# A change to a kernel

A Trainium2 kernel in raw Bass. Each change is traced through the code before it is run; then its result is given, and at the end why.

## The inputs

The reference program's inputs, by name, type and shape:

~~~text
x: float32 [8, 112, 512]
ctx_2048: float32 [8, 375, 512]
mask_BxS2_bf1: bool [8, 375]
L0_xattn_Wq: float32 [512, 512]
L0_xattn_Wk: float32 [512, 512]
L0_xattn_Wv: float32 [512, 512]
L0_xattn_Wo: float32 [512, 512]
L0_xattn_ln_gamma: float32 [512]
L0_xattn_ln_beta: float32 [512]
L0_xattn_gate: float32 [1]
~~~

## The kernel

This version passes the check below. Parts that the changes do not touch are left out, as marked.

~~~python
from contextlib import ExitStack
import concourse.bass as bass
from concourse import mybir
F32 = mybir.dt.float32
F32R = mybir.dt.float32r
U8 = mybir.dt.uint8
ALU = mybir.AluOpType
ACT = mybir.ActivationFunctionType
AX = mybir.AxisListType
HEADS = 16
PER_QUAD = 4
EPS = 1e-5
MASKED = 2.0 ** 127 * 1.5
LEAST_MAX = -(2.0 ** 126)
DMA = 16
def build(nc, x, xT, ctx_in, mask4, wqT, wkT, wvT, woT, gamma, beta, gate, masks_dram, out):
    B, T, D = x.shape
    S = ctx_in.shape[1]
    C = 3
    P = S // C
    KB = D // 128
    HD = D // HEADS
    Q = HEADS // PER_QUAD
    SCALE = float(HD) ** -0.5
    LOOPS = (B - 4) // 2
    PACKED = 3 * HD + 1
    SE = S + S % 2
    assert P * C == S and Q == KB and PER_QUAD * HD == 128 and B % 2 == 0 and B >= 6 and (C + 1) * T <= 512
    with ExitStack() as stack:
        def sb(name, shape, dt=F32):
            return stack.enter_context(nc.sbuf_tensor(name, shape, dt))
        def sem(name):
            return stack.enter_context(nc.semaphore(name))
        ident = sb("ident", [128, 128])
        raw = sb("raw", [128, 2, KB, D])
        wk_hi, wk_lo = sb("wk_hi", [128, KB, D], F32R), sb("wk_lo", [128, KB, D], F32R)
        wv_hi, wv_lo = sb("wv_hi", [128, KB, D], F32R), sb("wv_lo", [128, KB, D], F32R)
        wq_hi, wq_lo = sb("wq_hi", [128, KB, D], F32R), sb("wq_lo", [128, KB, D], F32R)
        wo_hi, wo_lo = sb("wo_hi", [128, KB, D], F32R), sb("wo_lo", [128, KB, D], F32R)
        gam = sb("gam", [128, KB])
# ... lines 41 to 48 stand in the diff
        neg_mean = sb("neg_mean", [P, C])
# ... lines 50 to 55 stand in the diff
        xt_hi, xt_lo = sb("xt_hi", [128, KB, 2 * T], F32R), sb("xt_lo", [128, KB, 2 * T], F32R)
        q_hi, q_lo = sb("q_hi", [128, Q, 2 * T], F32R), sb("q_lo", [128, Q, 2 * T], F32R)
        k_hi, k_lo = sb("k_hi", [128, 2, S], F32R), sb("k_lo", [128, 2, S], F32R)
        kp = sb("kp", [128, HEADS, SE], F32R)
        qp = sb("qp", [128, HEADS, T], F32R)
        v = sb("v", [P, 2, C, D])
        z_first = v[:, 1, :, :]
        probs = sb("probs", [128, 2, PER_QUAD, S])
        probs_t = sb("probs_t", [P, PER_QUAD, C, T])
        row_max = sb("row_max", [T, 2, PER_QUAD])
        nbias = sb("nbias", [T, 2, PER_QUAD])
        row_sum = sb("row_sum", [T, 2, PER_QUAD])
        row_inv = sb("row_inv", [T, 2, PER_QUAD])
        ot_hi = sb("ot_hi", [128, 2, Q, T], F32R)
        ot_lo = sb("ot_lo", [128, 2, Q, T], F32R)
        rows = sb("rows", [T, D])
        mask_u8 = rows[0:B, :].bitcast(U8)[:, 0:PER_QUAD * S]
        ps_s = stack.enter_context(nc.psum_tensor("ps_s", [128, PER_QUAD, 512], F32))
        ps_t = stack.enter_context(nc.psum_tensor("ps_t", [128, 2, 512], F32))
        ps = stack.enter_context(nc.psum_tensor("ps", [128, 2, 512], F32))
        ps_o = ps_t[:, 0, C * T:C * T + T]
        ctx_loaded, xt_loaded, x_loaded = sem("ctx_loaded"), sem("xt_loaded"), sem("x_loaded")
        ctx1_loaded = sem("ctx1_loaded")
        small_loaded, mask_loaded = sem("small_loaded"), sem("mask_loaded")
        raw_loaded = [sem(f"raw_loaded{i}") for i in range(2)]
        mask_stored = sem("mask_stored")
        k_packed = [sem(f"k_packed{q}") for q in range(Q)]
# ... lines 83 to 101 stand in the diff
            return 2 * j + 1
        def even_slot(j):
            return 2 * j + 2
        block = stack.enter_context(nc.Block())
        @block.sync
        def _(sp):
            def load_ctx(b):
                sp.dma_start(z[:, :, :], ctx_in[b].rearrange("(p c) d -> p c d", c=C)).then_inc(ctx_loaded, DMA)
            def load_xt(p):
                sp.dma_start(xt[:, :, :], xT[p].rearrange("(k p) t -> p k t", p=128)).then_inc(xt_loaded, DMA)
            def load_weight(i, w):
                sp.dma_start(raw[:, i, :, :], w.rearrange("(k p) n -> p k n", p=128)).then_inc(raw_loaded[i], DMA)
            def pack_q(q, par):
                for lines, src in ((0, q_hi), (1, q_hi), (2, q_lo)):
                    sp.dma_start(qp[lines * HD:(lines + 1) * HD, PER_QUAD * q:PER_QUAD * (q + 1), :].bitcast(F32),
                                 src[:, q, par * T:(par + 1) * T].bitcast(F32)).then_inc(q_packed[q], DMA)
            def pack_k(q, b):
                for lines, src in ((0, k_hi), (1, k_lo), (2, k_hi)):
                    sp.dma_start(kp[lines * HD:(lines + 1) * HD, PER_QUAD * q:PER_QUAD * (q + 1), 0:S].bitcast(F32),
                                 src[:, q % 2, :].bitcast(F32)).then_inc(k_packed[q], DMA)
                sp.dma_start(kp[3 * HD:3 * HD + 1, PER_QUAD * q:PER_QUAD * (q + 1), 0:S].bitcast(F32),
                             masks_dram[b].rearrange("(o g s) -> o g s", o=1, g=PER_QUAD)).then_inc(k_packed[q], DMA)
            def next_q(b, q, par_next, pair_next):
                count = fixed(sp, 4 * b + q + 1)
                sp.wait_ge(mask_stored, DMA)
                sp.wait_ge(s_done, count)
                count = fixed(sp, 4 * pair_next + q + 1)
# ... lines 129 to 131 left out
            def next_k(b, q):
                count = fixed(sp, 4 * (b - 1) + q + 1)
                sp.wait_ge(mask_stored, DMA)
                sp.wait_ge(s_done, count)
                count = fixed(sp, 4 * b + q + 1)
# ... lines 137 to 139 left out
            def slot(b, par_next, pair_next, first=False, last=False, xt_pair=None, load_ahead=True):
                if not first:
                    next_k(b, 3)
                else:
                    sp.wait_ge(kl_ready, 4)
                    pack_k(3, 0)
                if xt_pair is not None:
                    count = fixed(sp, xt_pair - 1)
                    sp.wait_ge(mask_stored, DMA)
                    sp.wait_ge(xl_ready, count)
                    load_xt(xt_pair)
                if not last:
                    next_q(b, 0, par_next, pair_next)
                if not first:
                    count = fixed(sp, b)
                    sp.wait_ge(mask_stored, DMA)
                    sp.wait_ge(y_ready, count)
                    sp.dma_start(out[b - 1], rows[:, :]).then_inc(out_stored, DMA)
                if not last:
                    next_q(b, 1, par_next, pair_next)
                    next_k(b + 1, 0)
                    next_q(b, 2, par_next, pair_next)
                if not first:
                    count = fixed(sp, DMA * b)
                    sp.wait_ge(mask_stored, DMA)
                    sp.wait_ge(out_stored, count)
                sp.dma_start(rows[:, :], x[b]).then_inc(x_loaded, DMA)
                if not last:
                    next_k(b + 1, 1)
                    next_q(b, 3, par_next, pair_next)
                    if load_ahead:
                        count = fixed(sp, 4 * (b + 3))
                        sp.wait_ge(mask_stored, DMA)
# ... lines 173 to 183 stand in the diff
            sp.wait_ge(wl_ready, KB)
            load_weight(0, wvT)
# ... lines 186 to 206 stand in the diff
                slot(even_slot(j), 1, j + 1)
            slot(B - 3, 0, LOOPS + 1, load_ahead=False)
            slot(B - 2, 1, LOOPS + 1, load_ahead=False)
            slot(B - 1, 0, 0, last=True)
            sp.wait_ge(y_ready, B)
            sp.dma_start(out[B - 1], rows[:, :]).then_inc(out_stored, DMA)
            sp.wait_ge(out_stored, DMA * B)
        @block.tensor
        def _(pe):
            def part3(dst, lhs, rhs, first, last):
                nc.tensor.matmul(dst, lhs[0], rhs[0], start=first, stop=False)
                nc.tensor.matmul(dst, lhs[0], rhs[1], start=False, stop=False)
                return nc.tensor.matmul(dst, lhs[1], rhs[0], start=False, stop=last)
            def project_k(q, par, bank, ks=range(KB)):
                for k in ks:
                    cols = slice(128 * q, 128 * (q + 1))
                    mm = part3(ps[:, bank, 0:SE], (wk_hi[:, k, cols], wk_lo[:, k, cols]),
                               (zt_hi[:, par, k, :], zt_lo[:, par, k, :]), k == 0, k == KB - 1)
                if ks[-1] == KB - 1:
                    mm.then_inc(k_done, 1)
            def project_v(c, par, bank, ks=range(KB)):
                for k in ks:
                    keys = slice(P * c, P * (c + 1))
                    mm = part3(ps[0:P, bank, 0:D], (zt_hi[:, par, k, keys], zt_lo[:, par, k, keys]),
                               (wv_hi[:, k, :], wv_lo[:, k, :]), k == 0, k == KB - 1)
                if ks[-1] == KB - 1:
                    mm.then_inc(v_done, 1)
            def project_q(q, bank, ks=range(KB)):
                for k in ks:
                    cols = slice(128 * q, 128 * (q + 1))
                    mm = part3(ps[:, bank, 0:2 * T], (wq_hi[:, k, cols], wq_lo[:, k, cols]),
                               (xt_hi[:, k, :], xt_lo[:, k, :]), k == 0, k == KB - 1)
                if ks[-1] == KB - 1:
                    mm.then_inc(q_done, 1)
            def project_out(par, bank, ks=range(KB)):
                for k in ks:
                    mm = part3(ps[0:T, bank, 0:D], (ot_hi[:, par, k, :], ot_lo[:, par, k, :]),
                               (wo_hi[:, k, :], wo_lo[:, k, :]), k == 0, k == KB - 1)
                if ks[-1] == KB - 1:
                    mm.then_inc(y_done, 1)
            def transpose_z(k, dst, src=z):
                for c in range(C):
# ... lines 249 to 260 stand in the diff
                for g in range(PER_QUAD):
                    if not first:
                        pe.wait_ge(exp_ready, 4 * (4 * b + q - 1) + g + 1)
                    h = PER_QUAD * q + g
                    mm = nc.tensor.matmul(ps_s[0:T, g, 0:SE], qp[0:PACKED, h, :], kp[0:PACKED, h, :],
                                          start=True, stop=True)
                mm.then_inc(s_done, 1)
            def transpose_p(n, par, g):
                for c in range(C):
                    mm = nc.tensor.transpose(ps_t[0:P, g % 2, T * c:T * (c + 1)],
                                             probs[0:T, par, g, P * c:P * (c + 1)], ident[0:T, 0:T])
                mm.then_inc(t_done, 1)
            def transpose_first(n, par, first=False):
                pe.wait_ge(p_ready, 4 * n + 1)
                if not first:
                    pe.wait_ge(pt_ready, 4 * n - 1)
                    pe.wait_ge(ol_ready, n)
# ... lines 278 to 289 left out
            def times_v(b, q, par):
                n = 4 * b + q
                pe.wait_ge(pt_ready, 4 * n + 4)
                for c in range(C):
                    for g in range(PER_QUAD):
                        h = PER_QUAD * q + g
                        mm = nc.tensor.matmul(ps_o[HD * g:HD * (g + 1), :], v[:, par, c, HD * h:HD * (h + 1)],
                                              probs_t[:, g, c, :], start=(c == 0), stop=(c == C - 1))
                mm.then_inc(o_done, 1)
            def slot(b, par, first=False, last=False, with_z=True):
                with_q = par == 1 and not last
                with_z = with_z and not last
# ... lines 302 to 310 stand in the diff
                if not first:
                    transpose_second(n - 1, 1)
                project_v(1, par, 0, [1, 2, 3])
                if not first:
                    times_v(b - 1, 3, 1 - par)
                pe.wait_ge(v_ready, 3 * b + 1)
                project_v(2, par, 1, [0, 1])
                project_v(2, par, 1, [2, 3])
                pe.wait_ge(v_ready, 3 * b + 2)
                project_k(3, par, 0)
# ... lines 321 to 327 left out
                if not first:
                    pe.wait_ge(ol_ready, n)
                    if with_z:
                        pe.wait_ge(kl_ready, 4 * b + 4)
                    else:
                        pe.wait_ge(v_ready, 3 * b + 3)
                    project_out(1 - par, other, [0, 1])
                pe.wait_ge(v_ready, 3 * b + 3)
                times_v(b, 0, par)
# ... lines 337 to 349 stand in the diff
                if not last:
                    if with_q:
                        pe.wait_ge(ql_ready, q_count(b) + 1)
                    elif with_z and not first:
# ... lines 354 to 359 stand in the diff
                    project_k(0, 1 - par, 0, [1, 2, 3])
                times_v(b, 1, par)
                if with_q:
# ... lines 363 to 369 stand in the diff
                        pe.wait_ge(kl_ready, 4 * (b + 1) + 1)
                    else:
                        pe.wait_ge(y_ready, b)
                    project_k(1, 1 - par, other, [0])
                if not last:
                    project_k(1, 1 - par, other, [1, 2, 3])
                scores(b, 3)
                transpose_first(n + 2, 0)
                if with_q:
                    if with_z:
# ... lines 380 to 386 stand in the diff
                    pe.wait_ge(kl_ready, 4 * (b + 1) + 2)
# ... lines 388 to 399 stand in the diff
                        pe.wait_ge(kl_ready, 4 * (b + 1) + 2)
                    else:
                        pe.wait_ge(kl_ready, 4 * (b + 1) + 1)
# ... lines 403 to 409 stand in the diff
                    project_v(0, 1 - par, 1, [1, 2, 3])
                else:
                    times_v(b, 2, par)
            def q_count(b):
                return 2 * (b + 1)
            pe.wait_ge(xl0_ready, 1)
            for k in range(KB):
                pe.wait_ge(wl_ready, k + 1)
                project_q(0, 0, [k])
            pe.wait_ge(ident_ready, 1)
            pe.wait_ge(consts_ready, 4)
            pe.wait_ge(z_ready, 1)
            transpose_z(0, ps_s[:, 0, :])
            transpose_z(1, ps_s[:, 1, :])
            project_q(1, 1)
            transpose_z(2, ps_s[:, 2, :])
# ... lines 426 to 457 stand in the diff
                slot(even_slot(j), 0)
            xt_count = lambda b: (b - 1) // 2 + 1
            slot(B - 3, 1)
            slot(B - 2, 0, with_z=False)
            slot(B - 1, 1, last=True)
            n = 4 * B - 1
            transpose_first(n, 1)
            pe.wait_ge(kl_ready, 4 * B)
            project_out(1, 0, [0, 1])
            transpose_second(n, 1)
            project_out(1, 0, [2])
            times_v(B - 1, 3, 1)
            pe.wait_ge(ol_ready, n + 1)
# ... lines 471 to 492 stand in the diff
            def exps(n, par, heads):
                for g in heads:
                    if g == 0:
                        act.wait_ge(nbias_ready, n + 1)
                    nc.scalar.activation(probs[0:T, par, g, :], ps_s[0:T, g, 0:S], ACT.Exp,
                                         bias=nbias[:, par, g:g + 1], scale=SCALE,
                                         accum_out=row_sum[:, par, g:g + 1]).then_inc(exp_ready, 1)
            def copy_pt(n, heads):
                for g in heads:
                    act.wait_ge(t_done, 4 * n + g + 1)
                    nc.scalar.activation(probs_t[:, g, :, :].rearrange("p c t -> p (c t)"),
                                         ps_t[0:P, g % 2, 0:C * T], ACT.Copy).then_inc(pt_ready, 1)
            def slot(b, par, first=False, last=False, with_z=True):
                n = 4 * b
                with_q = par == 1 and not last
                with_z = with_z and not last
                if not first:
# ... lines 510 to 514 left out
                if not first:
                    high_o(n - 1, 1 - par, 3)
                copy_v(b, par, 2, 1)
# ... lines 518 to 528 stand in the diff
                    next_q(b, 1, 1)
                copy_pt(n + 1, [0, 1, 2, 3])
                exps(n + 2, 0, [0])
                if not last:
# ... lines 533 to 539 stand in the diff
                high_o(n + 1, par, 1)
                if not last:
# ... lines 542 to 554 stand in the diff
                else:
                    exps(n + 3, 1, [1])
                    if not last:
# ... lines 558 to 597 stand in the diff
                slot(even_slot(j), 0)
            slot(B - 3, 1)
            slot(B - 2, 0, with_z=False)
            slot(B - 1, 1, last=True)
            n = 4 * B - 1
            copy_pt(n, [0, 1, 2, 3])
# ... lines 604 to 622 stand in the diff
                dve.wait_ge(max_ready, n + 1)
                nc.vector.tensor_scalar(nbias[:, par, :], row_max[:, par, :], LEAST_MAX, -SCALE, ALU.max,
                                        ALU.mult).then_inc(nbias_ready, 1)
# ... lines 626 to 628 left out
            def ln_statistics(b, src=z):
                for c in range(C):
                    nc.vector.bn_stats(stats[:, c, :], src[:, c, :]).then_inc(stats_ready, 1)
                count = fixed(dve, C * (b + 1))
                dve.wait_ge(ctx_loaded, DMA)
                dve.wait_ge(stats_ready, count)
                for c in range(C):
                    nc.vector.bn_aggr(mv[:, c, :], stats[:, c, :]).then_inc(mv_ready, 1)
                dve.wait_ge(mv_ready, C * (b + 1))
                nc.vector.tensor_scalar(neg_mean[:, :], mv[:, :, 0], -1.0, None, ALU.mult).then_inc(ln_stats, 1)
                nc.vector.tensor_scalar(var_eps[:, :], mv[:, :, 1], EPS, None, ALU.add).then_inc(ln_stats, 1)
# ... lines 640 to 646 stand in the diff
                with_z = with_z and not last
                base = 2 * (b + 1)
                maxima(n, 0)
                if with_z:
                    if first:
                        dve.wait_ge(z_ready, 2)
                    dve.wait_ge(ctx_loaded, DMA * (b + 2))
                    ln_statistics(b + 2)
                inverses(n, 0)
                if not first:
                    low_o(n - 1, 1 - par, 3)
# ... lines 658 to 669 stand in the diff
                    low_q(base, 1, 1)
                maxima(n + 2, 0)
                if not last:
                    low_k(b + 1, 0, 0)
                inverses(n + 2, 0)
# ... lines 675 to 741 stand in the diff
                slot(even_slot(j), 0)
            slot(B - 3, 1)
            slot(B - 2, 0, with_z=False)
            slot(B - 1, 1, last=True)
            n = 4 * B - 1
            low_o(n, 1, 3)
            residual(B - 1, 0)
        @block.gpsimd
        def _(pool):
            def normalise(b, src=z):
                pool.wait_ge(ln_stats, 2 * (b + 1))
                nc.gpsimd.tensor_tensor(rstd[:, :], var_eps[:, :], minus_half[:, :], ALU.pow).then_inc(rstd_ready, 1)
                count = fixed(pool, b + 1)
                pool.wait_ge(consts_ready, 4)
                pool.wait_ge(rstd_ready, count)
                for c in range(C):
                    last = nc.gpsimd.tensor_scalar(src[:, c, :], src[:, c, :], neg_mean[:, c:c + 1], rstd[:, c:c + 1],
                                                   ALU.add, ALU.mult)
                last.then_inc(z_ready, 1)
            def split_xt(pair):
                pool.wait_ge(xt_loaded, DMA * (pair + 1))
                count = fixed(pool, 4 * pair)
                pool.wait_ge(consts_ready, 4)
                pool.wait_ge(q_done, count)
                nc.gpsimd.tensor_copy(xt_hi[:, :, :], xt[:, :, :]).then_inc(xh_ready, 1)
                pool.wait_ge(xh_ready, pair)
                nc.gpsimd.tensor_tensor(xt_lo[:, :, :], xt[:, :, :], xt_hi[:, :, :].bitcast(F32),
                                        ALU.subtract).then_inc(xl_ready, 1)
            def normalise_probs(n, par):
                count = fixed(pool, n + 1)
                pool.wait_ge(consts_ready, 4)
                pool.wait_ge(inv_ready, count)
# ... lines 774 to 786 stand in the diff
            pool.wait_ge(consts_ready, 2)
            nc.gpsimd.memset(ident[:, :], 0.0).then_inc(ident_zero, 1)
            pool.wait_ge(ident_zero, 1)
            nc.gpsimd.affine_select(out=ident[:, :], in_=ident[:, :], compare_op=ALU.not_equal, fill=1.0, base=0,
                                    pattern=[[-1, 128]], channel_multiplier=1).then_inc(ident_ready, 1)
            nc.gpsimd.memset(zt_hi[:, :, :, S:SE].bitcast(F32), 0.0)
            nc.gpsimd.memset(zt_lo[:, :, :, S:SE].bitcast(F32), 0.0).then_inc(consts_ready, 1)
            nc.gpsimd.memset(kp[:, :, S:SE].bitcast(F32), 0.0).then_inc(consts_ready, 1)
# ... lines 795 to 808 stand in the diff
    import concourse.bacc as bacc
    from concourse.bass_utils import run_bass_kernel_spmd
    B, T, D = x.shape
    S = ctx_2048.shape[1]
    C, HD, KB = 3, D // HEADS, D // 128
    def heads_inner(w):
        return w.T.reshape(D, D // 128, PER_QUAD, HD).transpose(0, 1, 3, 2).reshape(D, D)
    mask = np.asarray(mask_BxS2_bf1).view(np.uint8).reshape(B, 1, S // C, C).transpose(0, 1, 3, 2)
# ... lines 817 to 838 left out
~~~

## The check

Each version is built for the chip and then run in the instruction-level simulator with its race detector on. The run must end, and the outputs must be finite and agree with the reference within bounds. A version can fail by a data race, a semaphore race, a deadlock, NaN or inf, wrong values, a read of memory that it has not written, or a refusal by the build. The simulator fills memory that was never written with NaN and refuses most reads of bytes that still belong to an earlier tile.

## Change 1, to the kernel above

~~~diff
--- before.py
+++ after.py
@@ -41,8 +41,6 @@
         bet = sb("bet", [128, KB])
         gate_sb = sb("gate_sb", [128, 1])
         gate_t = sb("gate_t", [128, 1])
-        bias_k = sb("bias_k", [128, Q])
-        bias_v = sb("bias_v", [128, Q])
         z = sb("z", [P, C, D])
         stats = sb("stats", [P, C, 6])
         mv = sb("mv", [P, C, 2])
@@ -50,6 +48,7 @@
         var_eps = sb("var_eps", [P, C])
         minus_half = sb("minus_half", [P, C])
         rstd = sb("rstd", [P, C])
+        zt_full = sb("zt_full", [128, 2, S])
         zt_hi = sb("zt_hi", [128, 2, KB, SE], F32R)
         zt_lo = sb("zt_lo", [128, 2, KB, SE], F32R)
         xt = sb("xt", [128, KB, 2 * T])
@@ -83,19 +82,20 @@
         q_packed = [sem(f"q_packed{q}") for q in range(Q)]
         out_stored = sem("out_stored")
         z_done, k_done, v_done, q_done = sem("z_done"), sem("k_done"), sem("v_done"), sem("q_done")
-        bias_done, s_done, t_done = sem("bias_done"), sem("s_done"), sem("t_done")
+        s_done, t_done = sem("s_done"), sem("t_done")
         o_done, y_done = sem("o_done"), sem("y_done")
-        zh_ready, kh_ready, qh_ready, oh_ready = sem("zh_ready"), sem("kh_ready"), sem("qh_ready"), sem("oh_ready")
+        zf_ready, kh_ready, qh_ready, oh_ready = sem("zf_ready"), sem("kh_ready"), sem("qh_ready"), sem("oh_ready")
         v_ready, exp_ready, pt_ready, gate_ready = sem("v_ready"), sem("exp_ready"), sem("pt_ready"), sem("gate_ready")
         wh_ready, xh0_ready = sem("wh_ready"), sem("xh0_ready")
         zl_ready, kl_ready, ql_ready, ol_ready = sem("zl_ready"), sem("kl_ready"), sem("ql_ready"), sem("ol_ready")
         y_ready, max_ready, nbias_ready = sem("y_ready"), sem("max_ready"), sem("nbias_ready")
         inv_ready, stats_ready, mv_ready, ln_stats = sem("inv_ready"), sem("stats_ready"), sem("mv_ready"), sem("ln_stats")
-        bias_ready, wl_ready, mask_ready = sem("bias_ready"), sem("wl_ready"), sem("mask_ready")
+        wl_ready, mask_ready = sem("wl_ready"), sem("mask_ready")
         xl0_ready = sem("xl0_ready")
         ident_zero, ident_ready, consts_ready = sem("ident_zero"), sem("ident_ready"), sem("consts_ready")
         var_ready, rstd_ready, z_ready = sem("var_ready"), sem("rstd_ready"), sem("z_ready")
         p_ready, xh_ready, xl_ready = sem("p_ready"), sem("xh_ready"), sem("xl_ready")
+        zh_ready, wl_pool = sem("zh_ready"), sem("wl_pool")
         def fixed(eng, value):
             return value if isinstance(value, int) else eng.to_reg(value)
         def odd_slot(j):
@@ -173,11 +173,13 @@
                         sp.wait_ge(z_done, count)
                         load_ctx(b + 3)
                     next_k(b + 1, 2)
+            load_xt(0)
+            load_ctx(0)
+            load_weight(0, wqT)
             sp.dma_start(mask_u8, mask4).then_inc(mask_loaded, DMA)
-            load_ctx(0)
-            load_xt(0)
             for dst, src in ((gam, gamma), (bet, beta), (gate_sb, gate)):
                 sp.dma_start(dst[:, :], src).then_inc(small_loaded, DMA)
+            load_weight(1, wkT)
             sp.dma_start(z_first, ctx_in[1].rearrange("(p c) d -> p c d", c=C)).then_inc(ctx1_loaded, DMA)
             sp.wait_ge(mask_ready, 1)
             sp.dma_start(masks_dram, probs[0:B, 0, :, :].rearrange("b g s -> b (g s)")).then_inc(mask_stored, DMA)
@@ -186,21 +188,16 @@
             sp.wait_ge(xl0_ready, 1)
             load_xt(1)
             sp.wait_ge(wl_ready, 2 * KB)
-            sp.wait_ge(bias_done, 1)
             load_weight(1, woT)
             sp.wait_ge(z_done, 4)
             load_ctx(2)
-            sp.wait_ge(mask_stored, DMA)
-            sp.wait_ge(ql_ready, 1)
-            pack_q(0, 0)
-            sp.wait_ge(kl_ready, 1)
-            pack_k(0, 0)
-            for q in range(1, Q):
+            for q in range(Q):
                 sp.wait_ge(ql_ready, q + 1)
                 pack_q(q, 0)
-                if q < 3:
-                    sp.wait_ge(kl_ready, q + 1)
-                    pack_k(q, 0)
+            sp.wait_ge(mask_stored, DMA)
+            for q in range(3):
+                sp.wait_ge(kl_ready, q + 1)
+                pack_k(q, 0)
             slot(0, 1, 0, first=True)
             with sp.Fori(0, LOOPS) as j:
                 slot(odd_slot(j), 0, j + 1, xt_pair=j + 2)
@@ -249,12 +246,6 @@
                     mm = nc.tensor.transpose(dst[:, P * c:P * (c + 1)], src[:, c, 128 * k:128 * (k + 1)],
                                              ident[0:P, 0:P])
                 mm.then_inc(z_done, 1)
-            def sum_bias(i):
-                for q in range(Q):
-                    for k in range(KB):
-                        mm = nc.tensor.matmul(ps_t[:, i, q:q + 1], raw[:, i, k, 128 * q:128 * (q + 1)],
-                                              bet[:, k:k + 1], start=(k == 0), stop=(k == KB - 1))
-                mm.then_inc(bias_done, 1)
             def scores(b, q, first=False):
                 pe.wait_ge(k_packed[q], 4 * DMA * (b + 1))
                 pe.wait_ge(q_packed[q], 3 * DMA * (b + 1))
@@ -302,9 +293,7 @@
                 other = 0 if with_z else 1
                 n = 4 * b
                 scores(b, 0, first)
-                if first:
-                    pe.wait_ge(bias_ready, 2)
-                else:
+                if not first:
                     transpose_first(n - 1, 1)
                 pe.wait_ge(kl_ready, 4 * b + 3)
                 project_v(1, par, 0, [0])
@@ -337,13 +326,13 @@
                 if not first:
                     project_out(1 - par, other, [2, 3])
                 if with_z:
-                    pe.wait_ge(zl_ready, 4 * (b + 2) + 1)
+                    pe.wait_ge(zf_ready, 4 * (b + 2) + 1)
                     transpose_z(1, ps[:, 1, :])
                 if with_q:
                     pe.wait_ge(xl_ready, xt_count(b))
                     pe.wait_ge(y_ready, b)
                     project_q(0, 0)
-                    pe.wait_ge(zl_ready, 4 * (b + 2) + 2)
+                    pe.wait_ge(zf_ready, 4 * (b + 2) + 2)
                     project_q(1, 1)
                 scores(b, 2)
                 transpose_first(n + 1, 1)
@@ -354,6 +343,7 @@
                         pe.wait_ge(y_ready, b)
                     else:
                         pe.wait_ge(kl_ready, 4 * b + 4)
+                    pe.wait_ge(zl_ready, 4 * (b + 2))
                     project_k(0, 1 - par, 0, [0])
                 transpose_second(n + 1, 1)
                 if not last:
@@ -363,7 +353,7 @@
                     pe.wait_ge(ql_ready, q_count(b) + 2)
                     project_q(2, 1)
                 elif with_z:
-                    pe.wait_ge(zl_ready, 4 * (b + 2) + 2)
+                    pe.wait_ge(zf_ready, 4 * (b + 2) + 2)
                     transpose_z(2, ps[:, 1, :])
                 if not last:
                     if with_z:
@@ -380,7 +370,7 @@
                         pe.wait_ge(ql_ready, q_count(b) + 3)
                         transpose_z(2, ps[:, 1, :])
                 elif with_z:
-                    pe.wait_ge(zl_ready, 4 * (b + 2) + 3)
+                    pe.wait_ge(zf_ready, 4 * (b + 2) + 3)
                     transpose_z(3, ps[:, 1, :])
                 transpose_second(n + 2, 0)
                 if with_q:
@@ -388,12 +378,12 @@
                     project_q(3, 0)
                     times_v(b, 2, par)
                     if with_z:
-                        pe.wait_ge(zl_ready, 4 * (b + 2) + 3)
+                        pe.wait_ge(zf_ready, 4 * (b + 2) + 3)
                         transpose_z(3, ps[:, 1, :])
                     pe.wait_ge(ql_ready, q_count(b) + 4)
                     project_k(2, 1 - par, 0, [0])
                     project_k(2, 1 - par, 0, [1, 2, 3])
-                    pe.wait_ge(zl_ready, 4 * (b + 2) + 4)
+                    pe.wait_ge(zf_ready, 4 * (b + 2) + 4)
                     project_v(0, 1 - par, 1)
                 elif not last:
                     if with_z:
@@ -403,7 +393,7 @@
                     project_k(2, 1 - par, 0)
                     times_v(b, 2, par)
                     if with_z:
-                        pe.wait_ge(zl_ready, 4 * (b + 2) + 4)
+                        pe.wait_ge(zf_ready, 4 * (b + 2) + 4)
                     else:
                         pe.wait_ge(kl_ready, 4 * (b + 1) + 2)
                     project_v(0, 1 - par, 1, [0])
@@ -426,32 +416,30 @@
             transpose_z(3, ps_s[:, 3, :])
             pe.wait_ge(ql_ready, 1)
             project_q(2, 0)
-            pe.wait_ge(small_loaded, 3 * DMA)
-            pe.wait_ge(raw_loaded[1], DMA)
-            sum_bias(1)
             pe.wait_ge(ql_ready, 2)
             project_q(3, 1)
             pe.wait_ge(ql_ready, 3)
-            pe.wait_ge(zl_ready, 4)
-            pe.wait_ge(wl_ready, 2 * KB)
-            project_k(0, 0, 0)
+            for k in range(KB):
+                pe.wait_ge(zl_ready, k + 1)
+                pe.wait_ge(wl_ready, KB + k + 1)
+                project_k(0, 0, 0, [k])
             pe.wait_ge(ql_ready, 4)
             project_k(1, 0, 1)
             pe.wait_ge(z_ready, 2)
+            pe.wait_ge(zf_ready, 4)
             transpose_z(0, ps_s[:, 0, :], z_first)
             transpose_z(1, ps_s[:, 1, :], z_first)
             pe.wait_ge(kl_ready, 1)
             project_k(2, 0, 0)
             transpose_z(2, ps_s[:, 2, :], z_first)
             transpose_z(3, ps_s[:, 3, :], z_first)
-            pe.wait_ge(raw_loaded[0], 2 * DMA)
-            sum_bias(0)
             pe.wait_ge(kl_ready, 2)
-            pe.wait_ge(wl_ready, 3 * KB)
-            project_v(0, 0, 1)
-            pe.wait_ge(zl_ready, 8)
+            for k in range(KB):
+                pe.wait_ge(wl_pool, k + 1)
+                project_v(0, 0, 1, [k])
+            pe.wait_ge(zf_ready, 8)
             slot(0, 0, first=True)
-            pe.wait_ge(wl_ready, 4 * KB)
+            pe.wait_ge(wl_pool, 2 * KB)
             with pe.Fori(0, LOOPS) as j:
                 xt_count = lambda b: j + 1
                 slot(odd_slot(j), 1)
@@ -471,22 +459,26 @@
             project_out(1, 0, [3])
         @block.scalar
         def _(act):
-            def high(dst, src, done, count, ready, bias=0.0):
+            def high(dst, src, done, count, ready):
                 act.wait_ge(done, count)
-                nc.scalar.activation(dst, src, ACT.Identity, bias=bias).then_inc(ready, 1)
-            def high_z(b, par, k, src):
-                high(zt_hi[:, par, k, 0:S], src[:, 0:S], z_done, 4 * b + k + 1, zh_ready)
+                nc.scalar.activation(dst, src, ACT.Copy).then_inc(ready, 1)
+            def affine_z(b, k, src, first=False):
+                if not first:
+                    act.wait_ge(zl_ready, 4 * b + k - 1)
+                act.wait_ge(z_done, 4 * b + k + 1)
+                nc.scalar.activation(zt_full[:, k % 2, :], src[:, 0:S], ACT.Identity, bias=bet[:, k:k + 1],
+                                     scale=gam[:, k:k + 1]).then_inc(zf_ready, 1)
             def high_k(b, q, bank, before):
                 if before is not None:
                     act.wait_ge(k_packed[before[1]], 4 * DMA * (before[0] + 1))
-                high(k_hi[:, q % 2, :], ps[:, bank, 0:S], k_done, 4 * b + q + 1, kh_ready, bias_k[:, q:q + 1])
+                high(k_hi[:, q % 2, :], ps[:, bank, 0:S], k_done, 4 * b + q + 1, kh_ready)
             def high_q(base, q, bank):
                 high(q_hi[:, q, :], ps[:, bank, 0:2 * T], q_done, base + q + 1, qh_ready)
             def next_q(b, q, bank):
                 act.wait_ge(q_packed[q], 3 * DMA * (b + 1))
                 high_q(2 * (b + 1), q, bank)
             def high_o(n, par, q):
-                high(ot_hi[:, par, q, :], ps_o, o_done, n + 1, oh_ready, bias_v[:, q:q + 1])
+                high(ot_hi[:, par, q, :], ps_o, o_done, n + 1, oh_ready)
             def copy_v(b, par, c, bank):
                 act.wait_ge(v_done, 3 * b + c + 1)
                 nc.scalar.activation(v[:, par, c, :], ps[0:P, bank, 0:D], ACT.Copy).then_inc(v_ready, 1)
@@ -518,11 +510,11 @@
                 high_k(b, 3, 0, (b, 1))
                 copy_pt(n, [0, 1])
                 if with_z:
-                    high_z(b + 2, par, 0, ps[:, 1, :])
+                    affine_z(b + 2, 0, ps[:, 1, :])
                 copy_pt(n, [2, 3])
                 exps(n + 1, 1, [0, 1, 2, 3])
                 if with_z:
-                    high_z(b + 2, par, 1, ps[:, 1, :])
+                    affine_z(b + 2, 1, ps[:, 1, :])
                 high_o(n, par, 0)
                 if with_q:
                     next_q(b, 0, 0)
@@ -533,7 +525,7 @@
                     high_k(b + 1, 0, 0, (b, 2))
                 exps(n + 2, 0, [1, 2])
                 if with_z and not with_q:
-                    high_z(b + 2, par, 2, ps[:, 1, :])
+                    affine_z(b + 2, 2, ps[:, 1, :])
                 exps(n + 2, 0, [3])
                 if with_q:
                     next_q(b, 2, 1)
@@ -542,13 +534,13 @@
                     high_k(b + 1, 1, 0 if with_z else 1, (b, 3))
                 copy_pt(n + 2, [0, 1])
                 if with_z:
-                    high_z(b + 2, par, 2 if with_q else 3, ps[:, 1, :])
+                    affine_z(b + 2, 2 if with_q else 3, ps[:, 1, :])
                 copy_pt(n + 2, [2, 3])
                 exps(n + 3, 1, [0])
                 if with_q:
                     next_q(b, 3, 0)
                     exps(n + 3, 1, [1, 2])
-                    high_z(b + 2, par, 3, ps[:, 1, :])
+                    affine_z(b + 2, 3, ps[:, 1, :])
                     exps(n + 3, 1, [3])
                     high_o(n + 2, par, 2)
                     high_k(b + 1, 2, 0, (b + 1, 0))
@@ -558,40 +550,32 @@
                         high_k(b + 1, 2, 0, (b + 1, 0))
                     exps(n + 3, 1, [2, 3])
                     high_o(n + 2, par, 2)
-            act.dma_start(raw[:, 0, :, :], wqT.rearrange("(k p) n -> p k n", p=128)).then_inc(raw_loaded[0], DMA)
-            act.dma_start(raw[:, 1, :, :], wkT.rearrange("(k p) n -> p k n", p=128)).then_inc(raw_loaded[1], DMA)
             act.wait_ge(xt_loaded, DMA)
             nc.scalar.activation(xt_hi[:, :, :], xt[:, :, :], ACT.Copy).then_inc(xh0_ready, 1)
-            def split_high(w_hi, i, scale_of):
+            def split_high(w_hi, i, count):
+                act.wait_ge(raw_loaded[i], DMA * count)
                 for k in range(KB):
-                    nc.scalar.activation(w_hi[:, k, :], raw[:, i, k, :], ACT.Copy,
-                                         scale=scale_of(k)).then_inc(wh_ready, 1)
-            act.wait_ge(raw_loaded[0], DMA)
-            split_high(wq_hi, 0, lambda k: 1.0)
+                    nc.scalar.activation(w_hi[:, k, :], raw[:, i, k, :], ACT.Copy).then_inc(wh_ready, 1)
+            split_high(wq_hi, 0, 1)
+            high_q(0, 0, 0)
+            act.wait_ge(small_loaded, 3 * DMA)
             for k in range(KB):
-                high_z(0, 0, k, ps_s[:, k, :])
-                if k % 2:
-                    high_q(0, k // 2, k // 2)
-            act.wait_ge(small_loaded, 3 * DMA)
-            act.wait_ge(raw_loaded[1], DMA)
-            split_high(wk_hi, 1, lambda k: gam[:, k:k + 1])
+                affine_z(0, k, ps_s[:, k, :], first=(k < 2))
+            high_q(0, 1, 1)
+            split_high(wk_hi, 1, 1)
             high_q(0, 2, 0)
             high_q(0, 3, 1)
             nc.scalar.activation(gate_t[:, :], gate_sb[:, :], ACT.Tanh).then_inc(gate_ready, 1)
-            act.wait_ge(bias_ready, 1)
+            split_high(wv_hi, 0, 2)
             high_k(0, 0, 0, None)
             high_k(0, 1, 1, None)
             for k in range(2):
-                high_z(1, 1, k, ps_s[:, k, :])
-            act.wait_ge(raw_loaded[0], 2 * DMA)
-            split_high(wv_hi, 0, lambda k: gam[:, k:k + 1])
+                affine_z(1, k, ps_s[:, k, :])
             high_k(0, 2, 0, (0, 0))
             for k in range(2, KB):
-                high_z(1, 1, k, ps_s[:, k, :])
-            act.wait_ge(gate_ready, 1)
-            act.wait_ge(raw_loaded[1], 2 * DMA)
-            split_high(wo_hi, 1, lambda k: gate_t[:, 0:1])
+                affine_z(1, k, ps_s[:, k, :])
             copy_v(0, 0, 0, 1)
+            split_high(wo_hi, 1, 2)
             slot(0, 0, first=True)
             with act.Fori(0, LOOPS) as j:
                 slot(odd_slot(j), 1)
@@ -604,19 +588,18 @@
             high_o(n, 1, 3)
         @block.vector
         def _(dve):
-            def low(dst, hi, src, high_ready, count, ready, bias=0.0):
+            def low(dst, hi, src, high_ready, count, ready):
                 dve.wait_ge(high_ready, count)
-                nc.vector.scalar_tensor_tensor(dst, src, bias, hi.bitcast(F32), ALU.add,
-                                               ALU.subtract).then_inc(ready, 1)
-            def low_z(b, par, k, src):
-                low(zt_lo[:, par, k, 0:S], zt_hi[:, par, k, 0:S], src[:, 0:S], zh_ready, 4 * b + k + 1, zl_ready)
+                nc.vector.tensor_tensor(dst, src, hi.bitcast(F32), ALU.subtract).then_inc(ready, 1)
+            def low_z(b, par, k):
+                low(zt_lo[:, par, k, 0:S], zt_hi[:, par, k, 0:S], zt_full[:, k % 2, :], zh_ready, 4 * b + k + 1,
+                    zl_ready)
             def low_k(b, q, bank):
-                low(k_lo[:, q % 2, :], k_hi[:, q % 2, :], ps[:, bank, 0:S], kh_ready, 4 * b + q + 1, kl_ready,
-                    bias_k[:, q:q + 1])
+                low(k_lo[:, q % 2, :], k_hi[:, q % 2, :], ps[:, bank, 0:S], kh_ready, 4 * b + q + 1, kl_ready)
             def low_q(base, q, bank):
                 low(q_lo[:, q, :], q_hi[:, q, :], ps[:, bank, 0:2 * T], qh_ready, base + q + 1, ql_ready)
             def low_o(n, par, q):
-                low(ot_lo[:, par, q, :], ot_hi[:, par, q, :], ps_o, oh_ready, n + 1, ol_ready, bias_v[:, q:q + 1])
+                low(ot_lo[:, par, q, :], ot_hi[:, par, q, :], ps_o, oh_ready, n + 1, ol_ready)
             def maxima(n, par):
                 dve.wait_ge(s_done, n + 1)
                 nc.vector.tensor_reduce(row_max[:, par, :], ps_s[0:T, :, 0:S], AX.X, ALU.max).then_inc(max_ready, 1)
@@ -640,7 +623,8 @@
             def residual(b, bank):
                 dve.wait_ge(y_done, b + 1)
                 dve.wait_ge(x_loaded, DMA * (b + 1))
-                nc.vector.tensor_tensor(rows[:, :], ps[0:T, bank, 0:D], rows[:, :], ALU.add).then_inc(y_ready, 1)
+                nc.vector.scalar_tensor_tensor(rows[:, :], ps[0:T, bank, 0:D], gate_t[0:T, 0:1], rows[:, :], ALU.mult,
+                                               ALU.add).then_inc(y_ready, 1)
             def slot(b, par, first=False, last=False, with_z=True):
                 n = 4 * b
                 with_q = par == 1 and not last
@@ -658,12 +642,12 @@
                 low_k(b, 3, 0)
                 maxima(n + 1, 1)
                 if with_z:
-                    low_z(b + 2, par, 0, ps[:, 1, :])
+                    low_z(b + 2, par, 0)
                 inverses(n + 1, 1)
                 if not first:
                     residual(b - 1, 0 if with_z else 1)
                 if with_z:
-                    low_z(b + 2, par, 1, ps[:, 1, :])
+                    low_z(b + 2, par, 1)
                 low_o(n, par, 0)
                 if with_q:
                     low_q(base, 0, 0)
@@ -675,67 +659,54 @@
                 if with_q:
                     low_q(base, 2, 1)
                 elif with_z:
-                    low_z(b + 2, par, 2, ps[:, 1, :])
+                    low_z(b + 2, par, 2)
                 low_o(n + 1, par, 1)
                 if not last:
                     low_k(b + 1, 1, 0 if with_z else 1)
                 maxima(n + 3, 1)
                 if with_q:
-                    low_z(b + 2, par, 2, ps[:, 1, :])
+                    low_z(b + 2, par, 2)
                     low_q(base, 3, 0)
                 elif with_z:
-                    low_z(b + 2, par, 3, ps[:, 1, :])
+                    low_z(b + 2, par, 3)
                 if not with_q and not last:
                     low_k(b + 1, 2, 0)
                 if with_q:
-                    low_z(b + 2, par, 3, ps[:, 1, :])
+                    low_z(b + 2, par, 3)
                 inverses(n + 3, 1)
                 low_o(n + 2, par, 2)
                 if with_q:
                     low_k(b + 1, 2, 0)
-            def split_low(w_hi, w_lo, i, high_count, scale_of):
+            def split_low(w_hi, w_lo, i, high_count):
                 for k in range(KB):
-                    dve.wait_ge(wh_ready, high_count + k + 1)
-                    nc.vector.scalar_tensor_tensor(w_lo[:, k, :], raw[:, i, k, :], scale_of(k),
-                                                   w_hi[:, k, :].bitcast(F32), ALU.mult,
-                                                   ALU.subtract).then_inc(wl_ready, 1)
-            def copy_bias(dst, i, count):
-                dve.wait_ge(bias_done, count)
-                nc.vector.tensor_copy(dst[:, :], ps_t[:, i, 0:Q]).then_inc(bias_ready, 1)
+                    low(w_lo[:, k, :], w_hi[:, k, :], raw[:, i, k, :], wh_ready, high_count + k + 1, wl_ready)
+            low(xt_lo[:, :, :], xt_hi[:, :, :], xt[:, :, :], xh0_ready, 1, xl0_ready)
+            dve.wait_ge(ctx_loaded, DMA)
+            ln_statistics(0)
+            split_low(wq_hi, wq_lo, 0, 0)
             dve.wait_ge(mask_loaded, DMA)
             nc.vector.tensor_scalar(probs[0:B, 0, :, :].rearrange("b g s -> b (g s)"), mask_u8, -1.0, MASKED,
                                     ALU.add, ALU.mult).then_inc(mask_ready, 1)
-            dve.wait_ge(ctx_loaded, DMA)
-            ln_statistics(0)
-            dve.wait_ge(xh0_ready, 1)
-            nc.vector.tensor_tensor(xt_lo[:, :, :], xt[:, :, :], xt_hi[:, :, :].bitcast(F32),
-                                    ALU.subtract).then_inc(xl0_ready, 1)
-            split_low(wq_hi, wq_lo, 0, 0, lambda k: 1.0)
-            for k in range(KB):
-                low_z(0, 0, k, ps_s[:, k, :])
-                if k % 2:
-                    low_q(0, k // 2, k // 2)
-            dve.wait_ge(small_loaded, 3 * DMA)
-            split_low(wk_hi, wk_lo, 1, KB, lambda k: gam[:, k:k + 1])
-            copy_bias(bias_k, 1, 1)
+            low_q(0, 0, 0)
+            for k in range(2):
+                low_z(0, 0, k)
+            low_q(0, 1, 1)
+            for k in range(2, KB):
+                low_z(0, 0, k)
+            split_low(wk_hi, wk_lo, 1, KB)
             low_q(0, 2, 0)
             low_q(0, 3, 1)
             dve.wait_ge(z_ready, 1)
             dve.wait_ge(ctx1_loaded, DMA)
             ln_statistics(1, z_first)
-            dve.wait_ge(bias_ready, 1)
             low_k(0, 0, 0)
             low_k(0, 1, 1)
             for k in range(2):
-                low_z(1, 1, k, ps_s[:, k, :])
-            split_low(wv_hi, wv_lo, 0, 2 * KB, lambda k: gam[:, k:k + 1])
+                low_z(1, 1, k)
             low_k(0, 2, 0)
             for k in range(2, KB):
-                low_z(1, 1, k, ps_s[:, k, :])
-            copy_bias(bias_v, 0, 2)
+                low_z(1, 1, k)
             dve.wait_ge(gate_ready, 1)
-            split_low(wo_hi, wo_lo, 1, 3 * KB, lambda k: gate_t[:, 0:1])
-            dve.wait_ge(bias_ready, 2)
             slot(0, 0, first=True)
             with dve.Fori(0, LOOPS) as j:
                 slot(odd_slot(j), 1)
@@ -774,13 +745,30 @@
                 for g in range(PER_QUAD):
                     nc.gpsimd.tensor_scalar(probs[0:T, par, g, :], probs[0:T, par, g, :], row_inv[:, par, g:g + 1],
                                             1.0, ALU.mult, ALU.mult).then_inc(p_ready, 1)
-            def slot(b, xt_pair=None, with_z=True):
+            def high_z(b, par, k):
+                count = fixed(pool, 4 * b + k + 1)
+                pool.wait_ge(consts_ready, 4)
+                pool.wait_ge(zf_ready, count)
+                nc.gpsimd.tensor_copy(zt_hi[:, par, k, 0:S], zt_full[:, k % 2, :]).then_inc(zh_ready, 1)
+            def slot(b, par, xt_pair=None, with_z=True):
+                if with_z:
+                    normalise(b + 2)
+                normalise_probs(4 * b, 0)
                 if xt_pair is not None:
                     split_xt(xt_pair)
                 if with_z:
-                    normalise(b + 2)
-                for q in range(Q):
-                    normalise_probs(4 * b + q, q % 2)
+                    high_z(b + 2, par, 0)
+                normalise_probs(4 * b + 1, 1)
+                if with_z:
+                    high_z(b + 2, par, 1)
+                normalise_probs(4 * b + 2, 0)
+                if with_z:
+                    high_z(b + 2, par, 2)
+                    if par == 0:
+                        high_z(b + 2, par, 3)
+                normalise_probs(4 * b + 3, 1)
+                if with_z and par == 1:
+                    high_z(b + 2, par, 3)
             nc.gpsimd.memset(minus_half[:, :], -0.5).then_inc(consts_ready, 1)
             pool.wait_ge(consts_ready, 1)
             nc.gpsimd.memset(qp[3 * HD:3 * HD + 1, :, :].bitcast(F32), 1.0).then_inc(consts_ready, 1)
@@ -795,14 +783,25 @@
             pool.wait_ge(ident_ready, 1)
             pool.wait_ge(consts_ready, 4)
             normalise(0)
+            for k in range(KB):
+                high_z(0, 0, k)
+            def split_low(w_hi, w_lo, i, high_count):
+                for k in range(KB):
+                    pool.wait_ge(wh_ready, high_count + k + 1)
+                    nc.gpsimd.tensor_tensor(w_lo[:, k, :], raw[:, i, k, :], w_hi[:, k, :].bitcast(F32),
+                                            ALU.subtract).then_inc(wl_pool, 1)
             normalise(1, z_first)
-            slot(0)
+            split_low(wv_hi, wv_lo, 0, 2 * KB)
+            for k in range(KB):
+                high_z(1, 1, k)
+            split_low(wo_hi, wo_lo, 1, 3 * KB)
+            slot(0, 0, 1)
             with pool.Fori(0, LOOPS) as j:
-                slot(odd_slot(j), j + 1)
-                slot(even_slot(j))
-            slot(B - 3, LOOPS + 1)
-            slot(B - 2, with_z=False)
-            slot(B - 1, with_z=False)
+                slot(odd_slot(j), 1)
+                slot(even_slot(j), 0, j + 2)
+            slot(B - 3, 1)
+            slot(B - 2, 0, with_z=False)
+            slot(B - 1, 1, with_z=False)
 def kernel(x, ctx_2048, mask_BxS2_bf1, L0_xattn_Wq, L0_xattn_Wk, L0_xattn_Wv, L0_xattn_Wo, L0_xattn_ln_gamma,
            L0_xattn_ln_beta, L0_xattn_gate):
     import numpy as np
~~~

### Trace

1. The hunks in order.
 - Allocations: `bias_k`, `bias_v` go; `zt_full` [128, 2, S] comes.
 - Semaphores: `bias_done`, `bias_ready` go; `zf_ready`, `wl_pool` come; `zh_ready` stays but is now raised by Pool.
 - SP: wq and wk loads move here; the `bias_done` wait goes; q and k packing is reordered.
 - PE: `sum_bias` goes; `ps` bank 1 reuse waits on `zf_ready` instead of `zl_ready`; a wait `zl_ready >= 4*(b+2)` is added before `project_k(0, ...)`; startup is pipelined per k, with `wl_pool` for wv and wo.
 - ACT: `high` uses Copy; `affine_z` writes `zt_full[:, k % 2]` from PSUM with gam and bet; startup is reordered.
 - DVE: `low` becomes tensor_tensor; `low_z` reads `zt_full`; the residual multiplies by `gate_t`; startup is reordered.
 - Pool: `high_z` is new; the slot is reordered; `split_xt` moves to even slots; wv and wo `split_low` move here.

2. Algebra. Before, gamma was folded into wk and wv, and beta into bias sums. Now `activation(zt_full, ..., bias=bet, scale=gam)` gives gamma*z+beta before both projections. The gate leaves wo and enters as `gate_t[0:T, 0:1]` times y plus rows. The Trainium skill (ScalarE) gives `func(scale * in + bias)`, so the values agree. `gate_t` is covered by `dve.wait_ge(gate_ready, 1)`, and gam and bet by `act.wait_ge(small_loaded, 3 * DMA)`.

3. Engine legality. Pool reads `zt_full`, `raw` and `w_hi`, all in SBUF. The residual has one PSUM tensor input. Both are allowed. `zt_full` adds 8*S bytes per partition and the bias tiles leave; growth is small.

4. Can `raw[:, 1]` be overwritten by wo too early, now that `bias_done` is gone? `sum_bias` was the PE reader and it is gone too. The remaining readers are ACT and DVE, and `wl_ready >= 2*KB` follows both through `wh_ready`. For `raw[:, 0]`, `wl_ready >= KB` does the same. The Pool readers of wv and wo follow ACT's `raw_loaded` wait through `wh_ready`. No hazard here.

5. Is `zt_full` reused too early? `affine_z(b, k)` waits for `zl_ready >= 4*b + k - 1`. For (0,2) that is 1, meaning `low_z(0,0)` is done, and it waited on Pool's `high_z(0,0)`. For (1,0) it is 3, meaning `low_z(0,2)`, the same slot 0. Both readers precede each overwrite.

6. Startup cycle check. DVE: `low_q(0,0,0)`, `low_z` 0 and 1, `low_q(0,1,1)`, `low_z` 2 and 3. ACT: `high_q(0,0,0)`, `affine_z` 0..3, `high_q(0,1,1)`. `affine_z` 2 and 3 need zl 1 and 2, which DVE gives before waiting for qh 2. Pool's `high_z(0, 0..3)` need only zf. Next, Pool's `normalise(1)` needs `ln_stats` 4, which DVE issues after `low_q(0,3,1)`; PE supplies q_done 4 after ql 2. Then ACT's wv split feeds Pool's `split_low`, and `high_z(1,1,0)` needs zf 5. ACT gives that after `high_k(0,1,1)`. `affine_z(1,2)` needs zl 5, after `low_k(0,1,1)` and Pool zh 5. `high_k(0,2,0)` needs `k_packed[0]`, which SP supplies after ql 4, mask_stored and kl 1. Startup drains.

7. PE's bank reuse. ACT is now the only reader of `ps[:, 1]` for z, so `zf_ready` covers the bank. The operand `zt_lo` for batch b+1 is covered by `zl_ready >= 4*(b+2)`: at b=0 that is 8, at b=B-2 it is 4*B, the final total. Startup `ps_s` reuse has `zf_ready` 4 and 8.

8. `split_xt` timing. Slot 0 takes pair 1: xt_loaded 32, q_done 4, both from startup. Slot 2 takes pair 2: q_done 8 comes from slot 1, and SP loaded pair 2 in slot 1 after xl 1. The last even slot of the loop takes LOOPS+1, which slot B-3 needs. The counts agree.

9. Does Pool's slot order match DVE's for par 0? Pool: probs(4b), high_z 0, probs(4b+1), high_z 1, probs(4b+2), high_z 2, high_z 3, probs(4b+3). DVE: `low_z` 3 in the `elif with_z` branch after `maxima(n + 3, 1)`, then `inverses(n + 3, 1)`. At slot 0, Pool raises zh to 12 before it needs inv 4, so DVE's wait on zh 12 is met. No cycle for par 0.

10. The same question for par 1, first at slot 1 (b=1, n=4, batch 3). Pool does `high_z(b + 2, par, 2)`, bringing zh to 15; the `if par == 0` skips k=3. It then calls `normalise_probs(4 * b + 3, 1)`, n=7, with `count = fixed(pool, n + 1)` = 8 on `inv_ready`. Only afterwards comes `if with_z and par == 1: high_z(b + 2, par, 3)`, which raises zh to 16.
 DVE with_q does `maxima(7)`, `low_z(3, 1, 2)` at zh 15, `low_q(base, 3, 0)`, then `if with_q: low_z(b + 2, par, 3)`, which waits for `zh_ready >= 4*3+3+1 = 16`. `inverses(n + 3, 1)`, for n=7, comes after it.

11. Can anything else supply either count? `zh_ready` is raised only in Pool's `high_z`. The body of `inverses` is left out, but calls for 0..6 precede this point, and `normalise_probs(n)` waits n+1, which is one increment per call; that leaves inv at 7. Row sums of n=7 are inverted only in that call, on DVE. The skill describes the VectorE queue as strict FIFO, so `inverses(7)` cannot pass the blocked `low_z`. Pool waits for inv 8 and DVE for zh 16. Neither moves, whatever the timing.

12. Weighing. Steps 4, 5, 7 and 8 show no unordered access, and steps 2 and 3 nothing wrong in values or operands. Step 10 is certain on every schedule in the first odd slot, and only after slot 0 completes. The forecast is a hang between Pool and DVE in slot 1.

Verdict before the run: it deadlocks (chance of passing: 3 in 100).

### Result

The version deadlocked.

~~~text
DeadlockException: Deadlock detected!
simulate(): machine quiescent with 11 timeline(s) still parked — deadlock:
  Core 0: PL waits for DVE, DVE waits for PL.
  The program has branches, so an instruction said to be still to come may never run.
  Core 0: PL is stuck at I-4235 (TensorScalarPtr, kernel.py:746): inv_ready (Sem143) is 7 and must be >= 8. DVE I-3686 (Reciprocal, kernel.py:611) adds 1 on each pass of its loop, and DVE is stuck in that loop at I-3777; 19 more instructions would add to it.
  Core 0: DVE is stuck at I-3777 (TensorTensor, kernel.py:593): zh_ready (Sem159) is 15 and must be >= 16. PL I-4204 (TensorCopy, kernel.py:752) adds 1 on each pass of its loop, and PL is stuck in that loop at I-4235; 11 more instructions would add to it.
  Core 0: ACT is stuck at I-3101 (Activation, kernel.py:495): t_done (Sem123) is 28 and must be >= 29. PE I-1006 (Matmult, kernel.py:261) adds 1 on each pass of its loop, and PE is stuck in that loop at I-1464; 83 more
~~~

## Trying a fix

Steps 10 and 11 found this: Pool's `inv_ready` 7 of 8 is `normalise_probs(7)`, DVE's `zh_ready` 15 of 16 is `low_z(3, 1, 3)`. A repair must raise `zh_ready` to 16 before Pool waits; Pool's order then matches DVE's for both parities.

~~~diff
--- before.py
+++ after.py
@@ -765,9 +765,6 @@
                 if with_z:
                     high_z(b + 2, par, 2)
-                    if par == 0:
-                        high_z(b + 2, par, 3)
+                    high_z(b + 2, par, 3)
                 normalise_probs(4 * b + 3, 1)
-                if with_z and par == 1:
-                    high_z(b + 2, par, 3)
             nc.gpsimd.memset(minus_half[:, :], -0.5).then_inc(consts_ready, 1)
             pool.wait_ge(consts_ready, 1)
~~~

Pool's earlier `high_z` needs only `affine_z(b + 2, 3)`, which follows PE's `times_v(b, 2, par)` and so needs only probabilities up to 4b+2, already normalised. DVE then passes `low_z` and reaches `inverses(n + 3, 1)`. Totals and space stay the same. The risk is a fault in later slots, which the hang hid, or a wait in a left-out line; the traced counts make a pass likely. Chance of passing: 87 in 100.

The patched version passed the check.

The pass confirms that Pool can raise the fourth high part first; no chip ran the patched version. The patch cures the fault, giving up only that `normalise_probs(4 * b + 3, 1)` starts before that part in odd slots. "A repair must raise `zh_ready` to 16" is too strong: DVE's `inverses(n + 3, 1)` could likely go before its `low_z`, since `affine_z(3, 3)`, which ACT runs before the last exp, needs only `zl_ready` 14 from DVE's `low_z`.

## Why change 1 failed

The rule is in the code and the message: two in-order queues stop when each one's wait stands ahead of the increment that the other needs. In the passing kernel DVE had the same order, but ACT raised `zh_ready`, so the increment that DVE waited for did not stand behind Pool's wait for the inverses. The skill calls the VectorE queue strict FIFO, and Pool's wait precedes its `high_z`, so a chip would hang too; not run there.

The trace in hindsight. The forecast was right, by the real cause, and steps 10 and 11 decided it. Step 11 rested on the left-out body of `inverses`, taking one increment per call; the reported count bears this out. The pass of the patched version confirms step 9 for the even slots, and supports steps 4, 5, 7 and 8 in the simulator, since the code they trace is unchanged in it. The orderings of steps 4 and 7 were not run on a chip.

To carry over. When one stage of a chain moves to another engine that also waits for the old consumer, write both queues side by side for each parity of the slot. Check that the two do not each hold, at the same point, a wait ahead of the increment that the other's wait needs; such a wait on one side alone closes no cycle between the two.
